# A change to a kernel

A Trainium2 kernel in raw Bass. Each change is traced through the code before it is run; then its result is given, and at the end why.

## The kernel

This version passes the check below.

~~~python
import concourse.bass as bass
from concourse import mybir
from contextlib import ExitStack
P = 128
def rectangles(n):
    room = -(-n * (n - 1) // 2 // P) * P
    for rows in range(n, 0, -1):
        found, j1, at = [], n, 0
        while j1 > 1:
            for r in range(min(rows, j1 - 1), 0, -1):
                rest = (j1 - r) * (j1 - r - 1) // 2
                left, step = j1 - r - 1, max(r - 1, 1)
                least = (left // step) * step * (step - 1) // 2
                if at + r * (j1 - 1) + rest + least <= room:
                    break
            found.append((j1 - r, j1, at))
            at += r * (j1 - 1)
            j1 -= r
        if at <= room:
            return found, room
    raise ValueError(n)
def dlrm_tower(nc, cold_ids, hot_ids, dense, cold, hot, w_dense, w_pairs, b1, w2, b2, w3, out):
    fp32, fp32r, int32 = mybir.dt.float32, mybir.dt.float32r, mybir.dt.int32
    ACT, ALU = mybir.ActivationFunctionType, mybir.AluOpType
    D, B = dense.shape
    HOT = len(hot)
    NC = 1 + len(cold)
    N = NC + HOT
    H1, H2 = w2.shape[1] * P, w2.shape[2]
    M1 = H1 // P
    SIDES = 2
    SB = SIDES * P
    STEPS = B // SB
    RECTANGLES, PLACES = rectangles(N)
    C = PLACES // P
    S = 32
    Q = 4
    GROUPS = [range(q, min(q + Q, len(cold))) for q in range(0, len(cold), Q)]
    NG = len(GROUPS)
    CH = [t.shape[0] // P for t in hot]
    assert all(t.shape[0] % P == 0 for t in hot)
    LOTS, h = [], 0
    while h < HOT:
        n = 2 if h + 1 < HOT and CH[h + 1] == CH[h] else 1
        LOTS.append(range(h, h + n))
        h += n
    NL = len(LOTS)
    PIECES = []
    for lot, tables in enumerate(LOTS):
        ch = CH[tables[0]]
        for chunks in (range(0, ch // 2), range(ch // 2, ch)) if len(tables) > 1 else (range(ch),):
            PIECES.append((lot, chunks))
    NP = len(PIECES)
    LAST_PIECE = [max(n for n, (of, _) in enumerate(PIECES) if of == lot) for lot in range(NL)]
    RING = 3
    PIECE = max(len(chunks) * len(LOTS[lot]) for lot, chunks in PIECES) * SB
    NT = 3
    VISITS = [("cold", 0, 0), ("hot", 0, 0), ("cold", 0, 1), ("hot", 0, 1), ("cold", 0, 2), ("hot", 0, 2),
              ("cold", 0, 3), ("cold", 0, 4), ("cold", 1, 0), ("hot", 0, 3), ("cold", 1, 1), ("hot", 0, 4),
              ("cold", 1, 2), ("cold", 1, 3), ("cold", 1, 4)]
    assert len(VISITS) == SIDES * NG + NL
    BANK = [n % NT for n in range(len(VISITS))]
    PER_STEP = [BANK.count(k) for k in range(NT)]
    COLD_PER_STEP = [sum(BANK[n] == k for n, v in enumerate(VISITS) if v[0] == "cold") for k in range(NT)]
    def visits(i):
        return VISITS
    def visit(i, what, side, q):
        n = visits(i).index((what, side, q))
        k = BANK[n]
        return k, i * PER_STEP[k] + BANK[:n].count(k)
    def cold_filled(i, side, q):
        order = visits(i)
        n = order.index(("cold", side, q))
        k = BANK[n]
        return k, i * COLD_PER_STEP[k] + sum(BANK[m] == k for m in range(n + 1) if order[m][0] == "cold")
    ctx = ExitStack()
    with ctx:
        def sb(name, shape, dt=fp32):
            return ctx.enter_context(nc.sbuf_tensor(name, shape, dt))
        def pb(name, shape):
            return ctx.enter_context(nc.psum_tensor(name, shape, fp32))
        def sem(name):
            return ctx.enter_context(nc.semaphore(name))
        idx = sb("idx", [P, STEPS * SIDES, NC - 1], int32)
        rows = [sb(f"rows{s}", [P, NC - 1, D]) for s in range(SIDES)]
        dense_in = sb("dense_in", [P, SB])
        featT = [sb(f"featT{s}", [P, P * N + S]) for s in range(SIDES)]
        pairs = [sb(f"pairs{s}", [P, PLACES]) for s in range(SIDES)]
        denseT = sb("denseT", [P, SB])
        ident = sb("ident", [P, P])
        sizes = sorted(set(CH))
        row_no_int = sb("row_no_int", [P, sum(sizes)], int32)
        ids_wide = sb("ids_wide", [P, HOT, SB], int32)
        onehot = [sb(f"onehot{o}", [P, PIECE], fp32r) for o in range(RING)]
        table = [[sb(f"table{h}_{x}", [P, CH[h], D], fp32r) for x in ("high", "low")] for h in range(HOT)]
        wd = sb("wd", [P, H1])
        wp = sb("wp", [P, C, H1])
        w2s = sb("w2s", [P, M1, H2])
        w3s = sb("w3s", [P, H2])
        b1s = sb("b1s", [P, M1])
        b2s = sb("b2s", [P, H2])
        y_col = sb("y_col", [P, STEPS, SIDES])
        RAW_PLACES = 5
        RAW = max(max(CH) * D, H1)
        sizes_of = {"hid1": M1 * SB, "weighed": SIDES * H2, "pairsT": C * SB, "square": (N - 1) * S}
        arena = sb("arena", [P, max(RAW_PLACES * RAW, sum(sizes_of.values()))])
        raw = [arena[:, k * RAW:(k + 1) * RAW] for k in range(RAW_PLACES)]
        view, at = {}, 0
        for name, size in sizes_of.items():
            view[name] = arena[:, at:at + size]
            at += size
        hid1 = view["hid1"].rearrange("p (m b) -> p m b", b=SB)
        weighed = view["weighed"].rearrange("p (s h) -> p s h", h=H2)
        pairsT = view["pairsT"].rearrange("p (c b) -> p c b", b=SB)
        square = view["square"].rearrange("p (j i) -> p j i", i=S)
        bankT = [pb(f"bankT{k}", [P, 512]) for k in range(NT)]
        gram = pb("gram", [P, S, S])
        bankH = [pb(f"bankH{k}", [P, 512]) for k in range(2)]
        row_no_bank = pb("row_no", [P, sum(sizes), 1])
        row_no = row_no_bank[:, :, :]
        idx_loaded = sem("idx_loaded")
        ids_loaded = [sem(f"ids_loaded{lot}") for lot in range(NL)]
        dense_loaded = sem("dense_loaded")
        rows_loaded = [[sem(f"rows_loaded{s}_{q}") for q in range(NG)] for s in range(SIDES)]
        small_loaded = sem("small_loaded")
        raw_loaded = [sem(f"raw_loaded{k}") for k in range(RAW_PLACES)]
        high_ready = sem("high_ready")
        split_ready = sem("split_ready")
        wd_ready = sem("wd_ready")
        ident_zero = sem("ident_zero")
        ident_ready = sem("ident_ready")
        row_no_counted = sem("row_no_counted")
        row_no_ready = sem("row_no_ready")
        slack_ready = sem("slack_ready")
        bankT_full = [sem(f"bankT_full{k}") for k in range(NT)]
        bankT_free = [sem(f"bankT_free{k}") for k in range(NT)]
        onehot_ready = sem("onehot_ready")
        onehot_used = sem("onehot_used")
        denseT_ready = sem("denseT_ready")
        gram_full = sem("gram_full")
        square_ready = sem("square_ready")
        pairs_ready = sem("pairs_ready")
        pairsT_full = sem("pairsT_full")
        pairsT_ready = sem("pairsT_ready")
        hid1_full = sem("hid1_full")
        hid1_ready = sem("hid1_ready")
        hid2_full = sem("hid2_full")
        last_hid1_full = sem("last_hid1_full")
        last_hid1_ready = sem("last_hid1_ready")
        last_hid2_full = sem("last_hid2_full")
        biased = sem("biased")
        y_ready = sem("y_ready")
        y_stored = [sem(f"y_stored{k}") for k in range(2)]
        SMALL = 6
        block = ctx.enter_context(nc.Block())
        def by_sample(side):
            return featT[side][:, 0:P * N].rearrange("p (b n) -> p b n", n=N)
        def row_no_of(h, chunks):
            k = sum(size for size in sizes if size < CH[h])
            return row_no[:, k + chunks[0]:k + chunks[-1] + 1, :]
        def hidden1_at(m):
            return bankH[m // 2][:, (m % 2) * SB:(m % 2 + 1) * SB]
        def last_hidden1_at(side, m):
            if side == 0:
                return bankH[m % 2][:, m // 2 * P:(m // 2 + 1) * P]
            g = m % 2 * (S // 2) + m // 2 * (P // S)
            return gram[:, g:g + P // S, :].rearrange("p g j -> p (g j)")
        def hidden2_at(side):
            return bankH[0][:, side * H2:(side + 1) * H2]
        def wait(eng, semaphore, value):
            if not isinstance(value, int) or value > 0:
                eng.wait_ge(semaphore, value)
        @block.sync
        def _(sp):
            def load_raw(n):
                k = n % RAW_PLACES
                wait(sp, split_ready, n - RAW_PLACES + 1)
                sp.dma_start(raw[k][:, 0:CH[n] * D], hot[n].rearrange("(p c) d -> p (c d)", p=P))\
                  .then_inc(raw_loaded[k], 16)
            def load_dense(i):
                wait(sp, denseT_ready, i)
                sp.dma_start(dense_in[:, :], dense[:, i * SB:(i + 1) * SB]).then_inc(dense_loaded, 16)
            def load_ids(i, lot):
                wait(sp, onehot_ready, (i - 1) * NP + LAST_PIECE[lot] + 1 if i else 0)
                h0, h1 = LOTS[lot][0], LOTS[lot][-1] + 1
                sp.dma_start(ids_wide[:, h0:h1, :].rearrange("p h b -> p (h b)"),
                             hot_ids[i:i + 1, h0 * SB:h1 * SB].partition_broadcast(P)).then_inc(ids_loaded[lot], 16)
            def store(i):
                sp.wait_ge(y_ready, i + 2)
                sp.dma_start(out[i, :, :], y_col[:, i, :])\
                  .then_inc(y_stored[i % 2], 16)
            sp.dma_start(idx[:, :, :].rearrange("p t f -> p (t f)"), cold_ids).then_inc(idx_loaded, 16)
            load_ids(0, 0)
            load_raw(0)
            load_raw(1)
            load_ids(0, 1)
            load_raw(2)
            load_raw(3)
            load_dense(0)
            load_raw(4)
            for lot in range(2, NL):
                load_ids(0, lot)
            for n in range(RAW_PLACES, HOT):
                load_raw(n)
            sp.dma_start(wd[:, :], w_dense[:, 0, :]).then_inc(small_loaded, 16)
            wait(sp, split_ready, HOT - RAW_PLACES + 1)
            sp.dma_start(raw[HOT % RAW_PLACES][:, 0:H1], w_dense[:, 1, :]).then_inc(raw_loaded[HOT % RAW_PLACES], 16)
            for dst, src in ((wp[:, :, :], w_pairs), (w2s[:, :, :], w2), (w3s[:, :], w3), (b1s[:, :], b1), (b2s[:, :], b2)):
                sp.dma_start(dst, src).then_inc(small_loaded, 16)
            for i in range(1, STEPS):
                for lot in range(NL):
                    load_ids(i, lot)
                load_dense(i)
                if i > 1:
                    store(i - 2)
            store(STEPS - 2)
            store(STEPS - 1)
            for k in range(2):
                sp.wait_ge(y_stored[k], STEPS // 2 * 16)
        @block.gpsimd
        def _(pool):
            nc.gpsimd.memset(ident[:, :], 0.0).then_inc(ident_zero, 1)
            at = 0
            for size in sizes:
                nc.gpsimd.iota(row_no_int[:, at:at + size], [[1, size]], base=0, channel_multiplier=size)\
                  .then_inc(row_no_counted, 1)
                at += size
            pool.wait_ge(ident_zero, 1)
            nc.gpsimd.affine_select(out=ident[:, :], in_=ident[:, :], compare_op=ALU.not_equal, fill=1.0,
                                    base=0, pattern=[[-1, P]], channel_multiplier=1).then_inc(ident_ready, 1)
            pool.wait_ge(idx_loaded, 16)
            for i in range(STEPS):
                for side in range(SIDES):
                    for q, group in enumerate(GROUPS):
                        if i:
                            k, count = cold_filled(i - 1, side, q)
                            pool.wait_ge(bankT_full[k], count)
                        for slot in group:
                            nc.gpsimd.indirect_dma_start(
                                rows[side][:, slot, :], None, cold[slot][:, :],
                                bass.IndirectOffsetOnAxis(ap=idx[:, i * SIDES + side, slot:slot + 1], axis=0),
                            ).then_inc(rows_loaded[side][q], 16)
        @block.tensor
        def _(pe):
            def hot_lot(i, lot):
                k, before = visit(i, "hot", 0, lot)
                wait(pe, bankT_free[k], before)
                begun = False
                for n, (of, chunks) in enumerate(PIECES):
                    if of != lot:
                        continue
                    pe.wait_ge(onehot_ready, i * NP + (n + 1))
                    for t, h in enumerate(LOTS[lot]):
                        if isinstance(i, int) and i == 0:
                            pe.wait_ge(split_ready, h + 1)
                        o = bankT[k][:, t * SB:(t + 1) * SB]
                        for m, c in enumerate(chunks):
                            at = (m * len(LOTS[lot]) + t) * SB
                            for x in range(2):
                                last = nc.tensor.matmul(o, table[h][x][:, c, :], onehot[n % RING][:, at:at + SB],
                                                        start=not begun, stop=c == CH[h] - 1 and x == 1,
                                                        skip_group_check=True)
                                begun = True
                    last.then_inc(onehot_used, 1)
            def transpose_group(i, side, q):
                k, before = visit(i, "cold", side, q)
                pe.wait_ge(rows_loaded[side][q], i * (16 * len(GROUPS[q])) + 16 * len(GROUPS[q]))
                wait(pe, bankT_free[k], before)
                for n, slot in enumerate(GROUPS[q]):
                    last = nc.tensor.transpose(bankT[k][:, n * P:(n + 1) * P], rows[side][:, slot, :], ident[:, :])
                last.then_inc(bankT_full[k], 1)
            def products(i, side):
                upto = visits(i).index(("hot", 0, NL - 1) if side == 0 else ("cold", 1, NG - 1))
                for k in range(NT):
                    pe.wait_ge(bankT_free[k], i * PER_STEP[k] + BANK[:upto + 1].count(k))
                wait(pe, square_ready, i * SIDES + side)
                x = featT[side]
                for g in range(S):
                    for a in range(P // S):
                        at = (a * S + g) * N
                        last = nc.tensor.matmul(gram[a * S:(a + 1) * S, g, 0:N - 1], x[:, at:at + S],
                                                x[:, at + 1:at + N], start=True, stop=True)
                last.then_inc(gram_full, 1)
            def transpose_pairs(i, side):
                pe.wait_ge(pairs_ready, i * SIDES + (side + 1))
                if side == 0:
                    pe.wait_ge(y_ready, i + 1)
                for c in range(C):
                    last = nc.tensor.transpose(bankH[side][:, c * P:(c + 1) * P], pairs[side][:, c * P:(c + 1) * P],
                                               ident[:, :])
                last.then_inc(pairsT_full, 1)
            def layer1(i, m):
                if m == 0:
                    pe.wait_ge(pairsT_ready, i * SIDES + SIDES)
                    pe.wait_ge(denseT_ready, i + 1)
                o, w = hidden1_at(m), slice(m * P, (m + 1) * P)
                nc.tensor.matmul(o, wd[:, w], denseT[:, :], start=True, stop=False)
                for c in range(C):
                    last = nc.tensor.matmul(o, wp[:, c, w], pairsT[:, c, :], start=False, stop=c == C - 1)
                if m % 2:
                    last.then_inc(hid1_full, 1)
            def layer2(i, side, terms):
                for c in terms:
                    if side == 0 and c % 2 == 0:
                        pe.wait_ge(hid1_ready, i * 2 + (c // 2 + 1))
                    last = nc.tensor.matmul(hidden2_at(side), hid1[:, c, side * P:(side + 1) * P], w2s[:, c, :],
                                            start=c == 0, stop=c == M1 - 1)
                if M1 - 1 in terms:
                    last.then_inc(hid2_full, 1)
            def last_pairs(i, side):
                pe.wait_ge(pairs_ready, i * SIDES + (side + 1))
                for c in range(C):
                    last = nc.tensor.transpose(bankT[2 - side][:, c * P:(c + 1) * P],
                                               pairs[side][:, c * P:(c + 1) * P], ident[:, :])
                last.then_inc(pairsT_full, 1)
            def last_layer1(i, side):
                if side == 0:
                    pe.wait_ge(denseT_ready, i + 1)
                    pe.wait_ge(y_ready, i + 1)
                pe.wait_ge(pairsT_ready, i * SIDES + (side + 1))
                b = slice(side * P, (side + 1) * P)
                for m in range(M1):
                    if m > 1:
                        pe.wait_ge(last_hid1_ready, side * M1 + (m - 1))
                    o, w = last_hidden1_at(side, m), slice(m * P, (m + 1) * P)
                    nc.tensor.matmul(o, wd[:, w], denseT[:, b], start=True, stop=False)
                    for c in range(C):
                        last = nc.tensor.matmul(o, wp[:, c, w], pairsT[:, c, b], start=False, stop=c == C - 1)
                    last.then_inc(last_hid1_full, 1)
            def last_layer2(side):
                for c in range(M1):
                    pe.wait_ge(last_hid1_ready, side * M1 + (c + 1))
                    last = nc.tensor.matmul(bankT[side][:, 0:H2], hid1[:, c, side * P:(side + 1) * P], w2s[:, c, :],
                                            start=c == 0, stop=c == M1 - 1)
                last.then_inc(last_hid2_full, 1)
            def step(i, first=False):
                b = i - 1
                transpose_group(i, 0, 0)
                hot_lot(i, 0)
                transpose_group(i, 0, 1)
                hot_lot(i, 1)
                transpose_group(i, 0, 2)
                if not first:
                    transpose_pairs(b, 0)
                    transpose_pairs(b, 1)
                hot_lot(i, 2)
                transpose_group(i, 0, 3)
                if not first:
                    layer1(b, 0)
                    layer1(b, 1)
                transpose_group(i, 0, 4)
                transpose_group(i, 1, 0)
                hot_lot(i, 3)
                transpose_group(i, 1, 1)
                if not first:
                    layer1(b, 2)
                    layer1(b, 3)
                hot_lot(i, 4)
                transpose_group(i, 1, 2)
                if not first:
                    layer2(b, 0, range(M1))
                products(i, 0)
                transpose_group(i, 1, 3)
                if not first:
                    layer2(b, 1, range(M1 // 2))
                transpose_group(i, 1, 4)
                if not first:
                    layer2(b, 1, range(M1 // 2, M1))
                products(i, 1)
            for side in range(SIDES):
                pe.wait_ge(slack_ready, side + 1)
            pe.wait_ge(ident_ready, 1)
            step(0, first=True)
            pe.wait_ge(small_loaded, SMALL * 16)
            pe.wait_ge(wd_ready, 1)
            with pe.Fori(1, STEPS) as i:
                step(i)
            last = STEPS - 1
            last_pairs(last, 0)
            last_layer1(last, 0)
            last_pairs(last, 1)
            last_layer2(0)
            last_layer1(last, 1)
            last_layer2(1)
        @block.scalar
        def _(act):
            def high(n):
                k = n % RAW_PLACES
                act.wait_ge(raw_loaded[k], (n // RAW_PLACES + 1) * 16)
                nc.scalar.copy(table[n][0][:, :, :].rearrange("p c d -> p (c d)"), raw[k][:, 0:CH[n] * D])\
                  .then_inc(high_ready, 1)
            def copy_cold(i, side, q):
                k, count = cold_filled(i, side, q)
                act.wait_ge(bankT_full[k], count)
                group = GROUPS[q]
                nc.scalar.copy(by_sample(side)[:, :, 1 + group[0]:1 + group[-1] + 1].rearrange("p b n -> p n b"),
                               bankT[k][:, 0:len(group) * P].rearrange("p (n b) -> p n b", b=P)).then_inc(bankT_free[k], 1)
            def copy_hot(i, lot):
                k, _ = visit(i, "hot", 0, lot)
                act.wait_ge(onehot_used, i * NP + LAST_PIECE[lot] + 1)
                group, first = LOTS[lot], NC + LOTS[lot][0]
                src = bankT[k][:, 0:len(group) * SB].rearrange("p (n s b) -> p n s b", s=SIDES, b=P)
                for side in range(SIDES):
                    last = nc.scalar.copy(by_sample(side)[:, :, first:first + len(group)].rearrange("p b n -> p n b"),
                                          src[:, :, side, :])
                last.then_inc(bankT_free[k], 1)
            def place_dense(i):
                act.wait_ge(dense_loaded, i * 16 + 16)
                for side in range(SIDES):
                    nc.scalar.copy(by_sample(side)[:, :, 0], dense_in[:, side * P:(side + 1) * P])
            def copy_dense(i):
                nc.scalar.copy(denseT[:, :], dense_in[:, :]).then_inc(denseT_ready, 1)
            def copy_pairs(i, side):
                act.wait_ge(pairsT_full, i * SIDES + (side + 1))
                bank = bankT[2 - side] if i == STEPS - 1 else bankH[side]
                nc.scalar.copy(pairsT[:, :, side * P:(side + 1) * P],
                               bank[:, 0:C * P].rearrange("p (c b) -> p c b", b=P)).then_inc(pairsT_ready, 1)
            def hidden1(i, half):
                act.wait_ge(hid1_full, i * 2 + (half + 1))
                for m in (2 * half, 2 * half + 1):
                    last = nc.scalar.activation(hid1[:, m, :], hidden1_at(m), ACT.Relu, bias=b1s[:, m:m + 1])
                last.then_inc(hid1_ready, 1)
            def last_hidden1(side):
                for m in range(M1):
                    act.wait_ge(last_hid1_full, side * M1 + (m + 1))
                    nc.scalar.activation(hid1[:, m, side * P:(side + 1) * P], last_hidden1_at(side, m), ACT.Relu,
                                         bias=b1s[:, m:m + 1]).then_inc(last_hid1_ready, 1)
            def step(i):
                b = i - 1
                copy_cold(i, 0, 0)
                copy_hot(i, 0)
                copy_cold(i, 0, 1)
                copy_hot(i, 1)
                copy_cold(i, 0, 2)
                copy_pairs(b, 0)
                copy_pairs(b, 1)
                copy_hot(i, 2)
                copy_cold(i, 0, 3)
                hidden1(b, 0)
                place_dense(i)
                copy_cold(i, 0, 4)
                copy_cold(i, 1, 0)
                copy_hot(i, 3)
                copy_cold(i, 1, 1)
                hidden1(b, 1)
                copy_dense(i)
                copy_hot(i, 4)
                copy_cold(i, 1, 2)
                copy_cold(i, 1, 3)
                copy_cold(i, 1, 4)
            for h in (0, 1):
                high(h)
            copy_cold(0, 0, 0)
            place_dense(0)
            for h in (2, 3):
                high(h)
            copy_hot(0, 0)
            copy_cold(0, 0, 1)
            for h in (4, 5):
                high(h)
            copy_hot(0, 1)
            copy_cold(0, 0, 2)
            for h in range(6, HOT):
                high(h)
            copy_hot(0, 2)
            copy_cold(0, 0, 3)
            copy_cold(0, 0, 4)
            copy_cold(0, 1, 0)
            copy_hot(0, 3)
            copy_cold(0, 1, 1)
            copy_hot(0, 4)
            copy_cold(0, 1, 2)
            copy_cold(0, 1, 3)
            copy_cold(0, 1, 4)
            copy_dense(0)
            act.wait_ge(small_loaded, SMALL * 16)
            act.wait_ge(split_ready, HOT)
            act.wait_ge(wd_ready, 1)
            for i in range(1, STEPS):
                step(i)
            last = STEPS - 1
            copy_pairs(last, 0)
            last_hidden1(0)
            copy_pairs(last, 1)
            last_hidden1(1)
        @block.vector
        def _(dve):
            def low(n):
                k = n % RAW_PLACES
                dve.wait_ge(high_ready, n + 1)
                nc.vector.tensor_tensor(table[n][1][:, :, :].rearrange("p c d -> p (c d)"), raw[k][:, 0:CH[n] * D],
                                        table[n][0][:, :, :].rearrange("p c d -> p (c d)").bitcast(fp32), ALU.subtract)\
                  .then_inc(split_ready, 1)
            def piece(i, n):
                lot, chunks = PIECES[n]
                dve.wait_ge(ids_loaded[lot], i * 16 + 16)
                same = [m for m in range(n) if m % RING == n % RING]
                if same:
                    dve.wait_ge(onehot_used, i * NP + same[-1] + 1)
                elif i:
                    dve.wait_ge(onehot_used, (i - 1) * NP + max(m for m in range(NP) if m % RING == n % RING) + 1)
                h0, h1 = LOTS[lot][0], LOTS[lot][-1] + 1
                width = (h1 - h0) * SB
                shape = [P, len(chunks), width]
                made = onehot[n % RING][:, 0:len(chunks) * width].rearrange("p (c b) -> p c b", b=width)
                given = ids_wide[:, h0:h1, :].rearrange("p h b -> p (h b)").unsqueeze(1).broadcast_to(shape)
                nc.vector.tensor_tensor(made, given, row_no_of(h0, chunks).broadcast_to(shape), ALU.is_equal)\
                  .then_inc(onehot_ready, 1)
            def triangle(i, side):
                dve.wait_ge(gram_full, i * SIDES + (side + 1))
                wait(dve, pairs_ready, i * SIDES + side)
                nc.vector.transpose(square[:, :, :], gram[:, :, 0:N - 1].rearrange("p g j -> p j g"))\
                  .then_inc(square_ready, 1)
                wait(dve, pairsT_full, (i - 1) * SIDES + (side + 1))
                dve.wait_ge(square_ready, i * SIDES + (side + 1))
                for j0, j1, at in RECTANGLES:
                    width = j1 - 1
                    last = nc.vector.tensor_copy(
                        pairs[side][:, at:at + (j1 - j0) * width].rearrange("p (j i) -> p j i", i=width),
                        square[:, j0 - 1:j1 - 1, 0:width])
                last.then_inc(pairs_ready, 1)
            def results(i):
                dve.wait_ge(hid2_full, i * SIDES + SIDES)
                both = bankH[0][:, :].rearrange("p (s h) -> p s h", h=H2)
                nc.vector.tensor_tensor(both, both, b2s[:, :].unsqueeze(1).broadcast_to([P, SIDES, H2]), ALU.add)\
                  .then_inc(biased, 1)
                dve.wait_ge(biased, i + 1)
                for side in range(SIDES):
                    last = nc.vector.scalar_tensor_tensor(weighed[:, side, :], hidden2_at(side), 0.0, w3s[:, :],
                                                          ALU.max, ALU.mult, accum_out=y_col[:, i, side:side + 1])
                last.then_inc(y_ready, 1)
            def last_results(i, side):
                dve.wait_ge(last_hid2_full, side + 1)
                units = bankT[side][:, 0:H2]
                nc.vector.tensor_tensor(units, units, b2s[:, :], ALU.add).then_inc(biased, 1)
                dve.wait_ge(biased, i + side + 1)
                last = nc.vector.scalar_tensor_tensor(weighed[:, side, :], units, 0.0, w3s[:, :], ALU.max, ALU.mult,
                                                      accum_out=y_col[:, i, side:side + 1])
                if side == SIDES - 1:
                    last.then_inc(y_ready, 1)
            for side in range(SIDES):
                nc.vector.memset(featT[side][:, P * N:P * N + S], 0.0).then_inc(slack_ready, 1)
            nc.vector.memset(y_col[:, :, :], 0.0).then_inc(y_ready, 1)
            dve.wait_ge(row_no_counted, len(sizes))
            nc.vector.tensor_copy(row_no, row_no_int[:, :].unsqueeze(2)).then_inc(row_no_ready, 1)
            dve.wait_ge(row_no_ready, 1)
            for n in range(RING):
                piece(0, n)
            for h in range(4):
                low(h)
            piece(0, 3)
            low(4)
            low(5)
            piece(0, 4)
            piece(0, 5)
            low(6)
            piece(0, 6)
            low(7)
            low(8)
            piece(0, 7)
            piece(0, 8)
            dve.wait_ge(raw_loaded[HOT % RAW_PLACES], HOT // RAW_PLACES * 16 + 16)
            dve.wait_ge(small_loaded, SMALL * 16)
            nc.vector.tensor_tensor(wd[:, :], wd[:, :], raw[HOT % RAW_PLACES][:, 0:H1], ALU.add).then_inc(wd_ready, 1)
            dve.wait_ge(wd_ready, 1)
            for i in range(STEPS):
                if i < STEPS - 1:
                    for n in range(RING):
                        piece(i + 1, n)
                triangle(i, 0)
                if i:
                    results(i - 1)
                triangle(i, 1)
                if i < STEPS - 1:
                    for n in range(RING, NP):
                        piece(i + 1, n)
            for side in range(SIDES):
                last_results(STEPS - 1, side)
N_TABLES = 26
N_HOT = 9
def kernel(**inputs):
    import numpy as _np
    import concourse.bacc as _bacc
    from concourse import mybir as _mybir
    from concourse.bass_utils import run_bass_kernel_spmd as _run
    dense, ids = _np.asarray(inputs["r_dense_features"]), _np.asarray(inputs["ids"])
    tables = [_np.asarray(inputs[f"tbl_{f}"]) for f in range(N_TABLES)]
    w1, w2, w3 = (_np.asarray(inputs[n]) for n in ("W_top1", "W_top2", "W_top3"))
    b, d, n, h1, h2 = *dense.shape, N_TABLES + 1, w1.shape[1], w2.shape[1]
    by_size = sorted(range(N_TABLES), key=lambda f: len(tables[f]))
    hot, cold = by_size[:N_HOT], sorted(by_size[N_HOT:])
    filled = {f: _np.pad(tables[f], ((0, -len(tables[f]) % P), (0, 0))) for f in hot}
    feature = [0] + [1 + f for f in cold + hot]
    found, places = rectangles(n)
    w_pairs = _np.zeros((places, h1), w1.dtype)
    row = {}
    for i in range(n):
        for j in range(i + 1, n):
            row[i, j] = d + len(row)
    for j0, j1, at in found:
        for j in range(j0, j1):
            for i in range(j):
                pair = tuple(sorted((feature[i], feature[j])))
                w_pairs[at + (j - j0) * (j1 - 1) + i] = w1[row[pair]]
    w_pairs = w_pairs.reshape(-1, P, h1).transpose(1, 0, 2)
    w_dense = _np.stack([w1[0:d], w1[d + len(row):]], axis=1)
    step = 2 * P
    arrays = {
        "cold_ids": ids[:, cold].reshape(b // P, P, -1).transpose(1, 0, 2).reshape(P, -1),
        "hot_ids": ids[:, hot].reshape(b // step, step, -1).transpose(0, 2, 1).reshape(b // step, -1),
        "dense": dense.T,
        **{f"tbl_{f}": filled.get(f, tables[f]) for f in range(N_TABLES)},
        "w_dense": w_dense, "w_pairs": w_pairs,
        "b1": _np.asarray(inputs["b_top1"]).reshape(-1, P).T,
        "w2": w2.reshape(-1, P, h2).transpose(1, 0, 2),
        "b2": _np.broadcast_to(_np.asarray(inputs["b_top2"]).reshape(1, -1), (P, h2)),
        "w3": _np.broadcast_to(w3.reshape(1, -1), (P, h2)),
    }
    nc = _bacc.Bacc("TRN2", target_bir_lowering=False, num_devices=1)
    given = {k: _np.ascontiguousarray(a) for k, a in arrays.items()}
    ap = {k: nc.dram_tensor(f"in_{k}", a.shape, _mybir.dt.from_np(a.dtype), kind="ExternalInput").ap()
          for k, a in given.items()}
    out = nc.dram_tensor("out_y", (b // step, P, 2), _mybir.dt.float32, kind="ExternalOutput").ap()
    dlrm_tower(nc, ap["cold_ids"], ap["hot_ids"], ap["dense"], [ap[f"tbl_{f}"] for f in cold],
               [ap[f"tbl_{f}"] for f in hot], ap["w_dense"], ap["w_pairs"],
               ap["b1"], ap["w2"], ap["b2"], ap["w3"], out)
    r = _run(nc, [{f"in_{k}": a for k, a in given.items()}], core_ids=[0])
    return _np.asarray(r.results[0]["out_y"]).transpose(0, 2, 1).reshape(b, 1)
~~~

## The check

Each version is built for the chip and then run in the instruction-level simulator with its race detector on. The run must end, and the outputs must be finite and agree with the reference within bounds. A version can fail by a data race, a semaphore race, a deadlock, NaN or inf, wrong values, a read of memory that it has not written, or a refusal by the build. The simulator fills memory that was never written with NaN and refuses most reads of bytes that still belong to an earlier tile.

## Change 1, to the kernel above

~~~diff
--- before.py
+++ after.py
@@ -19,7 +19,7 @@
         if at <= room:
             return found, room
     raise ValueError(n)
-def dlrm_tower(nc, cold_ids, hot_ids, dense, cold, hot, w_dense, w_pairs, b1, w2, b2, w3, out):
+def dlrm_tower(nc, cold_ids, late_ids, hot_ids, dense, cold, hot, w_dense, w_pairs, b1, w2, b2, w3, out):
     fp32, fp32r, int32 = mybir.dt.float32, mybir.dt.float32r, mybir.dt.int32
     ACT, ALU = mybir.ActivationFunctionType, mybir.AluOpType
     D, B = dense.shape
@@ -37,6 +37,10 @@
     Q = 4
     GROUPS = [range(q, min(q + Q, len(cold))) for q in range(0, len(cold), Q)]
     NG = len(GROUPS)
+    LATE = len(cold) - 1
+    LATE_STEPS = range(3, STEPS, 2)
+    CHUNK = 16
+    CHUNKS = P // CHUNK
     CH = [t.shape[0] // P for t in hot]
     assert all(t.shape[0] % P == 0 for t in hot)
     LOTS, h = [], 0
@@ -83,6 +87,7 @@
             return ctx.enter_context(nc.semaphore(name))
         idx = sb("idx", [P, STEPS * SIDES, NC - 1], int32)
         rows = [sb(f"rows{s}", [P, NC - 1, D]) for s in range(SIDES)]
+        late_rows = [sb(f"late_rows{k}", [P, D]) for k in range(2)]
         dense_in = sb("dense_in", [P, SB])
         featT = [sb(f"featT{s}", [P, P * N + S]) for s in range(SIDES)]
         pairs = [sb(f"pairs{s}", [P, PLACES]) for s in range(SIDES)]
@@ -122,6 +127,7 @@
         ids_loaded = [sem(f"ids_loaded{lot}") for lot in range(NL)]
         dense_loaded = sem("dense_loaded")
         rows_loaded = [[sem(f"rows_loaded{s}_{q}") for q in range(NG)] for s in range(SIDES)]
+        late_fetched = [sem(f"late_fetched{c}") for c in range(CHUNKS)]
         small_loaded = sem("small_loaded")
         raw_loaded = [sem(f"raw_loaded{k}") for k in range(RAW_PLACES)]
         high_ready = sem("high_ready")
@@ -185,6 +191,22 @@
                 h0, h1 = LOTS[lot][0], LOTS[lot][-1] + 1
                 sp.dma_start(ids_wide[:, h0:h1, :].rearrange("p h b -> p (h b)"),
                              hot_ids[i:i + 1, h0 * SB:h1 * SB].partition_broadcast(P)).then_inc(ids_loaded[lot], 16)
+            def fetch_late(n, c):
+                if n > 1 and c == 0:
+                    sp.wait_ge(rows_loaded[1][NG - 1], LATE_STEPS[n - 2] * 16 + 16)
+                _, numbers = nc.values_load_multi_w_load_instructions(
+                    late_ids[n:n + 1, c * CHUNK:(c + 1) * CHUNK], engines=[mybir.EngineType.SP],
+                    min_val=0, max_val=cold[LATE].shape[0] - 1,
+                    skip_runtime_bounds_check_because="row numbers of the table, which the DMA checks again")
+                for r, number in enumerate(numbers):
+                    p = c * CHUNK + r
+                    sp.dma_start(late_rows[n % 2][p:p + 1, :], cold[LATE][bass.ds(number, 1), :]).then_inc(late_fetched[c], 16)
+            def move_late(n):
+                for c in range(CHUNKS):
+                    sp.wait_ge(late_fetched[c], (n + 1) * CHUNK * 16)
+                k, count = cold_filled(LATE_STEPS[n] - 1, 1, NG - 1)
+                sp.wait_ge(bankT_full[k], count)
+                sp.dma_start(rows[1][:, LATE, :], late_rows[n % 2][:, :]).then_inc(rows_loaded[1][NG - 1], 16)
             def store(i):
                 sp.wait_ge(y_ready, i + 2)
                 sp.dma_start(out[i, :, :], y_col[:, i, :])\
@@ -208,9 +230,14 @@
             for dst, src in ((wp[:, :, :], w_pairs), (w2s[:, :, :], w2), (w3s[:, :], w3), (b1s[:, :], b1), (b2s[:, :], b2)):
                 sp.dma_start(dst, src).then_inc(small_loaded, 16)
             for i in range(1, STEPS):
+                n, half = (i - 1) // 2, (i - 1) % 2
                 for lot in range(NL):
                     load_ids(i, lot)
+                    if n < len(LATE_STEPS) and lot < CHUNKS // 2:
+                        fetch_late(n, half * (CHUNKS // 2) + lot)
                 load_dense(i)
+                if i in LATE_STEPS:
+                    move_late(LATE_STEPS.index(i))
                 if i > 1:
                     store(i - 2)
             store(STEPS - 2)
@@ -236,6 +263,8 @@
                             k, count = cold_filled(i - 1, side, q)
                             pool.wait_ge(bankT_full[k], count)
                         for slot in group:
+                            if side == 1 and slot == LATE and i in LATE_STEPS:
+                                continue
                             nc.gpsimd.indirect_dma_start(
                                 rows[side][:, slot, :], None, cold[slot][:, :],
                                 bass.IndirectOffsetOnAxis(ap=idx[:, i * SIDES + side, slot:slot + 1], axis=0),
@@ -607,6 +636,7 @@
     step = 2 * P
     arrays = {
         "cold_ids": ids[:, cold].reshape(b // P, P, -1).transpose(1, 0, 2).reshape(P, -1),
+        "late_ids": ids[:, cold[-1]].reshape(b // step, 2, P)[3::2, 1],
         "hot_ids": ids[:, hot].reshape(b // step, step, -1).transpose(0, 2, 1).reshape(b // step, -1),
         "dense": dense.T,
         **{f"tbl_{f}": filled.get(f, tables[f]) for f in range(N_TABLES)},
@@ -621,7 +651,7 @@
     ap = {k: nc.dram_tensor(f"in_{k}", a.shape, _mybir.dt.from_np(a.dtype), kind="ExternalInput").ap()
           for k, a in given.items()}
     out = nc.dram_tensor("out_y", (b // step, P, 2), _mybir.dt.float32, kind="ExternalOutput").ap()
-    dlrm_tower(nc, ap["cold_ids"], ap["hot_ids"], ap["dense"], [ap[f"tbl_{f}"] for f in cold],
+    dlrm_tower(nc, ap["cold_ids"], ap["late_ids"], ap["hot_ids"], ap["dense"], [ap[f"tbl_{f}"] for f in cold],
                [ap[f"tbl_{f}"] for f in hot], ap["w_dense"], ap["w_pairs"],
                ap["b1"], ap["w2"], ap["b2"], ap["w3"], out)
     r = _run(nc, [{f"in_{k}": a for k, a in given.items()}], core_ids=[0])
~~~

### Trace

1. The diff, hunk by hunk.
- The signature gains `late_ids`.
- New constants: `LATE` = 17 - 1 = 16, `LATE_STEPS` = 3, 5, 7, ..., `CHUNK` = 16, `CHUNKS` = 8.
- Two SBUF buffers `late_rows0/1` of [128, 128] fp32, 1 KiB per partition together.
- Eight semaphores `late_fetched[c]`.
- `fetch_late` and `move_late` on the sync queue: they read DRAM numbers into registers, write `late_rows`, copy it to `rows[1][:, 16, :]`, and increment `late_fetched[c]` and `rows_loaded[1][4]`.
- The sync step loop calls both.
- The gpsimd loop skips side 1, slot 16, on late steps.
- The host adds the `late_ids` array and passes it.

2. Host shapes. `ids[:, cold[-1]].reshape(b // step, 2, P)[3::2, 1]` gives one row of 128 numbers per late step, for side 1. This matches `idx[:, i * SIDES + 1, 16]` for i = 3, 5, ..., since `cold_ids` is blocked by 128 samples. `cold[LATE]` is the last cold table on both sides. Row p of the chunk, `c * CHUNK + r`, goes to partition p. The values are right.

3. Groups. 17 cold tables in fours give ranges 0-3, 4-7, 8-11, 12-15 and 16, so `NG` = 5 and slot 16 is alone in group 4. `rows_loaded[1][4]` therefore gains 16 per step, from gpsimd on ordinary steps and from `move_late` on late ones. The tensor wait `i * 16 + 16` still counts correctly.

4. Can increments from the two queues meet each other's wait on `rows_loaded[1][4]`? At step 3 gpsimd takes `pool.wait_ge(bankT_full[k], count)` and skips. Its step 4 increment follows a wait on the filling of step 3's group (1,4), which the tensor engine does only after `rows_loaded[1][4]` reaches 64, hence after the move has landed. The step 3 move itself follows `sp.wait_ge(bankT_full[k], count)` for step 2, which the step 2 gpsimd load precedes. The increments form a chain. This also orders the overwrite of `rows[1][:, 16, :]` after the earlier transpose has read it.

5. Reuse of `late_rows[n % 2]`. For n = 2, chunk 0 waits `rows_loaded[1][NG - 1]` for `LATE_STEPS[0] * 16 + 16` = 64, which is the completion of move 0. Chunks 1 to 7 come later on the same sequencer, so they are issued after that wait. The overwrite is ordered after the read; this buffer is clean.

6. When does each chunk fetch occur, relative to `move_late`? With `n, half = (i - 1) // 2, (i - 1) % 2`:
- i = 1: n = 0, chunks 0-3 (lots 0-3).
- i = 2: n = 0, chunks 4-7.
- i = 3: n = 1, chunks 0-3, then `load_dense(3)`, then `move_late(0)`.
- i = 4: n = 1, chunks 4-7.
- i = 5: n = 2, chunks 0-3, then `move_late(1)`.
The lots number five (9 hot tables, pairs where sizes agree: the asserted `VISITS` gives `NL` = 5), so `lot < 4` runs each time.

7. `late_fetched[c]` counting. Each chunk issues 16 DMAs of 16 increments, 256 per n. `move_late(0)` waits for `(0 + 1) * 16 * 16` = 256. For chunks 4-7, only n = 0 has been issued by then; a value of 256 means all of it landed. For chunks 0-3, n = 1 has already been issued in the same trip i = 3, so up to 512 increments may be on the way. Is n = 0 known to have finished before n = 1 starts to increment?

8. Candidates between the n = 0 fetches at i = 1 and the n = 1 fetches at i = 3: `load_ids` waits on `onehot_ready`, `load_dense` waits on `denseT_ready`, `store(0)` waits on `y_ready`. None depends on `late_rows` or `late_fetched`. The `if n > 1 and c == 0` wait does not run for n = 1, and even for n = 2 it waits for move 0, not for the increments of the n = 1 fetches. The register load of numbers says nothing about data DMAs already issued.

9. Does queue order help? All these DMAs leave from the sync queue, but the Trainium skill's page on DMA bandwidth and descriptors states that completion is not FIFO per issuing engine, and that two DMAs in flight on one semaphore let a wait pass on the later one's increments. For a [1, 128] fp32 row the sequencer posts the unused 16 - k increments at once without waiting for data. No wait on `late_fetched[0]` stands between the n = 0 increments and those of n = 1. `move_late(0)` would then read stale or unwritten `late_rows[0]`. This wait can be met by different increments.

10. The middle trip repeats it: at i = 5, `move_late(1)` waits 512 on `late_fetched[0..3]`, with n = 2 issued in the same trip. At the last late step, `n < len(LATE_STEPS)` stops further fetches, so the final move alone is unmixed. The fault needs at least two late steps, that is, six or more steps. B is not printed, but the `n > 1` branch and two buffers fit a longer run.

11. Deadlock? `move_late(0)` waits for the step 2 filling of (1,4). By then the sync queue has issued ids and dense for step 3, and step 2 needs nothing later from it. `load_ids(4)` follows, in time for `piece(4, n)` on the vector queue. The n = 2 wait for 64 is met by a move issued earlier. No cycle appears.

12. Builder matters. The [1, 128] destinations start at any partition, which a DMA may do. The growth of 1 KiB and eight semaphores is small; the total in SBUF cannot be formed since the `CH` values are not printed. Loading 16 registers at a time from a DRAM access, 128 numbers per late step, may strain the builder; the Trainium skill does not say, and nothing printed refuses it.

13. Weighing. The operands, the values, the chain on `rows_loaded[1][4]` and buffer reuse hold. The reuse of `late_fetched[0..3]` by the next fetch before the previous is waited for is not ordered by any line. It should be reported as a semaphore race, met first at `move_late(0)` in trip i = 3; a plain data race on `late_rows` is the consequence. A builder refusal of the register loads is the remaining alternative.

Verdict before the run: it fails with a semaphore race (chance of passing: 12 in 100).

### Result

The version failed with a semaphore race.

~~~text
SemaphoreRace: SP (I-1525) waits for semaphore $117 late_fetched0 >= 256, which can be met by SP (I-121) (incremented it to 16), SP (I-126) (incremented it to 32), SP (I-131) (incremented it to 48), SP (I-136) (incremented it to 64), SP (I-141) (incremented it to 80), SP (I-146) (incremented it to 96), SP (I-151) (incremented it to 112), SP (I-156) (incremented it to 128), SP (I-161) (incremented it to 144), SP (I-166) (incremented it to 160), SP (I-171) (incremented it to 176), SP (I-176) (incremented it to 192), SP (I-181) (incremented it to 208), SP (I-186) (incremented it to 224), SP (I-191) (incremented it to 240), SP (I-196) (incremented it to 256) and also by SP (I-1083) (incremented it to 272), SP (I-1088) (incremented it to 288), SP (I-1093) (incremented it to 304), SP (I-1098) (incremented it to 320), SP (I-1103) (incremented it to 336), SP (I-1108) (incremented it to 352), SP 
~~~

## Trying a fix

Step 9 found this. I-1525 is `move_late(0)` wanting 256 on `late_fetched0`; I-121 to I-196 are the n = 0 rows, I-1083 onward the n = 1 rows, where the message is cut. Each chunk needs its earlier increments awaited before reissue, which one wait in `fetch_late` supplies.

~~~diff
--- before.py
+++ after.py
@@ -193,4 +193,5 @@
                              hot_ids[i:i + 1, h0 * SB:h1 * SB].partition_broadcast(P)).then_inc(ids_loaded[lot], 16)
             def fetch_late(n, c):
+                wait(sp, late_fetched[c], n * CHUNK * 16)
                 if n > 1 and c == 0:
                     sp.wait_ge(rows_loaded[1][NG - 1], LATE_STEPS[n - 2] * 16 + 16)
~~~

Fetch n now starts on chunk c only after all n * 256 earlier increments, so those that `move_late` leaves uncounted come after those it counts, for all eight chunks. The new wait concerns only DMAs already issued, which depend on nothing later, so no cycle arises, and no semaphore or buffer is added. What remains is a second fault hidden behind the first, perhaps in the chain on `rows_loaded[1][4]`, which steps 4 and 5 found ordered. Chance of passing: 88 in 100.

The patched version stopped with an error in the simulator.

~~~text
RuntimeError: Attempt to update semaphore #116 rows_loaded1_4 but it's being used by a software dma
~~~

### A second try, on top of the first

The run no longer reports the race on `late_fetched0`; it shows a second fault that the first had hidden, one that step 4 passed over by looking only at order. The simulator refuses an update of `rows_loaded1_4`, semaphore #116, because a software DMA uses it. The indirect loads of group 4 on `gpsimd` add 16 to it at ordinary steps, and `move_late` adds 16 from `sp`, a hardware-generated DMA. The change's `then_inc(rows_loaded[1][NG - 1], 16)` in `move_late` set this off; no other semaphore is shared so. A separate semaphore would split the count that the tensor loop forms from a runtime `i`. Issuing the move from `gpsimd`, where the skipped load stood and after its `bankT_full` wait, keeps 16 per step and one kind of DMA.

~~~diff
--- before.py
+++ after.py
@@ -203,10 +203,4 @@
                     p = c * CHUNK + r
                     sp.dma_start(late_rows[n % 2][p:p + 1, :], cold[LATE][bass.ds(number, 1), :]).then_inc(late_fetched[c], 16)
-            def move_late(n):
-                for c in range(CHUNKS):
-                    sp.wait_ge(late_fetched[c], (n + 1) * CHUNK * 16)
-                k, count = cold_filled(LATE_STEPS[n] - 1, 1, NG - 1)
-                sp.wait_ge(bankT_full[k], count)
-                sp.dma_start(rows[1][:, LATE, :], late_rows[n % 2][:, :]).then_inc(rows_loaded[1][NG - 1], 16)
             def store(i):
                 sp.wait_ge(y_ready, i + 2)
@@ -238,6 +232,4 @@
                         fetch_late(n, half * (CHUNKS // 2) + lot)
                 load_dense(i)
-                if i in LATE_STEPS:
-                    move_late(LATE_STEPS.index(i))
                 if i > 1:
                     store(i - 2)
@@ -266,4 +258,9 @@
                         for slot in group:
                             if side == 1 and slot == LATE and i in LATE_STEPS:
+                                n = LATE_STEPS.index(i)
+                                for c in range(CHUNKS):
+                                    pool.wait_ge(late_fetched[c], (n + 1) * CHUNK * 16)
+                                nc.gpsimd.dma_start(rows[side][:, slot, :], late_rows[n % 2][:, :])\
+                                  .then_inc(rows_loaded[side][q], 16)
                                 continue
                             nc.gpsimd.indirect_dma_start(
~~~

Only `gpsimd` now updates `rows_loaded[1][4]`, still 16 per step, so the tensor wait and the 64 awaited at n = 2 stay right. The chunks that the move at step 3 awaits are issued in trips 1 and 2 of the sync loop, which need nothing from that move, so no cycle closes. The wait added to `fetch_late` keeps later increments ordered. The remaining risk is a fault in the simulator's handling of plain and indirect loads on one semaphore, or another hidden one. Chance of passing: 84 in 100.

The patched version passed the check.

The pass bears out both repairs together, not on a chip; the wait in `fetch_late` was never run without the second fault or the second patch. The two patches together cure both. They give up two things: a chunk of n + 1 starts only after that chunk's rows of n have landed, and `rows[1][:, 16, :]` is filled from `gpsimd` again at late steps, by one plain software DMA in place of the skipped indirect load, so that later loads on that queue also stand behind the `late_fetched` waits.

## Why change 1 failed

The rule that decides the first fault is the check's: different increments must not meet one wait. The Trainium skill's DMA page gives the reason: completion is not FIFO per issuing engine, and DMAs in flight that share a semaphore can pass a wait early. Increments left uncounted are harmless once ordered after the counted ones, and the wait at the head of `fetch_late` orders them so.

The second rule is the simulator's: a semaphore that a software DMA uses may not be updated by the `sp` queue's DMA, however well the two are ordered. Before the change no `late_fetched` existed, and `gpsimd` alone incremented `rows_loaded[1][4]`, with a `bankT_full` wait between one step's load and the next.

The trace in hindsight. The verdict before the run was right about the first fault. Steps 6 to 9 decided it. Step 12 left open whether loading 16 numbers at a time into registers would build; the version was built and reached the simulator. Step 10 took six or more steps as likely without B being printed; the increments past 256 confirm a second late fetch.

Step 4 asked whether the increments of `rows_loaded[1][4]` from two queues form a chain, but not whether a software and a hardware DMA may update one semaphore. The first try's run refused that. The patched version passes with the same 16 per step, all from `gpsimd`, so the chain between the two queues was itself never tested.

To carry over. When a prefetch for the next trip is issued on a DMA queue before the wait for the current one, check whether both increment one semaphore: the queue does not order completions, so give each in-flight slot its own semaphore, or wait for the earlier increments before issuing the next. Check also that a semaphore which software DMAs increment gets no increment from a hardware DMA.
